# A change to a kernel

A Trainium2 kernel in Tile for eight cores. Each change is traced through the code before it is run; then its result is given, and at the end why.

## The inputs

From the reference program:

~~~python
kernel_name = 'mk_macaron_d1_jaxref_r4_eac462'
~~~

The reference program's inputs, by name, type and shape, before any split over the cores:

~~~text
L0_attn_x: bfloat16 [16, 512, 256]
L0_attn_c_attn_w: bfloat16 [768, 256]
L0_attn_c_attn_b: bfloat16 [768]
L0_attn_q2l_w: bfloat16 [32, 16]
L0_attn_q2l_b: bfloat16 [32]
L0_attn_kv2l_w: bfloat16 [32, 16]
L0_attn_kv2l_b: bfloat16 [32]
L0_attn_l2o_w: bfloat16 [16, 32]
L0_attn_l2o_b: bfloat16 [16]
L0_attn_wqk_w: bfloat16 [32, 32]
L0_attn_wqk_b: bfloat16 [32]
L0_attn_cproj_w: bfloat16 [256, 256]
L0_attn_cproj_b: bfloat16 [256]
L0_ffn_wg: bfloat16 [64, 256]
L0_ffn_shared_w1: bfloat16 [1536, 256]
L0_ffn_shared_w2: bfloat16 [256, 768]
L0_ffn_expert_w1: bfloat16 [64, 1536, 256]
L0_ffn_expert_w2: bfloat16 [64, 256, 768]
~~~

## The kernel

This version passes the check below. Parts that the changes do not touch are left out, as marked.

~~~python
from contextlib import ExitStack, contextmanager
from itertools import chain
import numpy as np
import concourse.bass as bass
from concourse import mybir
from concourse.kernels.custom_comms import mesh
G8 = [list(range(8))]
A = mybir.AluOpType
AF = mybir.ActivationFunctionType
AX = mybir.AxisListType
BF, FH, F32, I32 = mybir.dt.bfloat16, mybir.dt.float16, mybir.dt.float32, mybir.dt.int32
CAP = 160
SC = 32 ** -0.5
NROW = 10240
PIECES = []
for _h in range(2):
    _e, _k = 4 * _h, 5 * _h
    PIECES += [(_k, _e, 0, 128, 0), (_k + 1, _e, 128, 32, 0), (_k + 1, _e + 1, 0, 32, 32), (_k + 1, _e + 1, 32, 64, 64),
               (_k + 2, _e + 1, 96, 64, 0), (_k + 2, _e + 2, 0, 64, 64), (_k + 3, _e + 2, 64, 64, 0),
               (_k + 3, _e + 2, 128, 32, 64), (_k + 3, _e + 3, 0, 32, 96), (_k + 4, _e + 3, 32, 128, 0)]
CHUNKS = [(0, 3), (3, 5), (5, 7), (7, 8), (8, 10)]
def input_shard_spec():
    s = ("core_a", "core_b", "hbm")
    return {"L0_ffn_expert_w1": (s, None, None), "L0_ffn_expert_w2": (s, None, None)}
def _consts():
# ... lines 26 to 34 left out
    E = np.zeros((32, 512), np.float16)
# ... lines 36 to 53 left out
    def row(slot, r):
        for k0, k1 in CHUNKS:
            if slot < k1 * 128:
                return k0 * 1024 + r * (k1 - k0) * 128 + slot - k0 * 128
# ... lines 58 to 61 left out
        for k0, _ in CHUNKS:
# ... lines 63 to 65 left out
    c["rowc"] = np.tile(NROW - rb, (128, 1)).astype(np.float32)
    c["rthr"] = np.tile(thr, (128, 1)).astype(np.float32)
    c["rjmp"] = np.tile(jmp, (128, 1)).astype(np.float32)
    c["iota"] = np.tile(np.arange(512), (128, 1)).astype(np.float16)
    k = np.arange(10)
    c["rvec"] = ((k[None] * 128 + p[:, None]) % 160).astype(np.float32)
    T = np.arange(64)
# ... lines 73 to 76 left out
def kernel(tc, ins, outs):
# ... lines 78 to 82 left out
    V, S, P_ = nc.vector, nc.scalar, nc.gpsimd
    const = tc.sbuf_pool(name="const", bufs=1)
    with const as cp, ExitStack() as es:
        sp = es.enter_context(tc.sbuf_pool(name="sp0", bufs=1))
        cb = es.enter_context(tc.sbuf_pool(name="cb0", bufs=1, reuse_waits="tile"))
        wps = ExitStack()
        wp = wps.enter_context(tc.sbuf_pool(name="wprep", bufs=1, reuse_waits="tile"))
        PP, T = {}, {}
        def use(a, b=None, s=None, v=None):
            T.update(A=a, B=b or a, S=s or a, V=v or b or a)
        @contextmanager
        def banks(name, **bufs):
            with tc.psum_pool(name=name, bufs=1, reuse_waits="tile") as pool:
                PP.update(pool=pool, bufs=bufs)
                yield
        def bank(kind, dt=F32):
            t = T[kind]
            return PP["pool"].tile([128, 512 if dt == F32 else 1024], dt, name="ps", tag=t, bufs=PP["bufs"][t])
        def psA():
            return bank("A"), bank("A")
        def psB(dt=F32):
            return bank("B", dt)
        X = cp.tile([128, 8, 256], F32, name="X")
        xv = i["x"].rearrange("(u r) (l p) c -> p r u l c", r=8, p=128)
        wgT = cp.tile([128, 2, 64], BF, name="wgT")
        C = {}
        CONST = _consts()
        WP = ("E", "mqk", "m16", "m32", "E16")
        def load_consts(pool, names, dt, nm, q):
            npdt = np.float32 if dt == F32 else np.float16
            w = sum(CONST[n].shape[1] for n in names)
            pk = np.zeros((128, w), npdt)
            t = pool.tile([128, w], dt, name="c_" + nm)
            o = 0
            for n in names:
                h, k = CONST[n].shape
                pk[:h, o:o + k] = CONST[n]
                C[n] = t[0:h, o:o + k]
                o += k
            q.dma_start(out=t[:], in_=nc.inline_tensor(pk, name="k_" + nm)[:, :])
        idf = cp.tile([128, 128], F32, name="idf")
        P_.memset(idf[:], 0.0)
        P_.affine_select(idf[:], idf[:], [[-1, 128]], A.not_equal, 1.0, base=0, channel_multiplier=1)
        idb = cp.tile([128, 128], BF, name="idb")
        V.tensor_copy(idb[:], idf[:])
        idh = cp.tile([128, 128], FH, name="idh")
        V.tensor_copy(idh[:], idf[:])
        C["identf"], C["ident"] = idf[:], idh[:]
        Xb = [wp.tile([128, 8, 256], BF, name="Xb")]
        wgn = cp.tile([64, 256], BF, name="wgn")
# ... lines 133 to 137 left out
        sw1 = cp.tile([128, 2, 1536], BF, name="sw1")
        sw2 = cp.tile([128, 6, 256], BF, name="sw2")
        cpT = cp.tile([128, 2, 256], BF, name="cpT")
        w1T = cp.tile([128, 8, 2, 1536], BF, name="w1T")
        w2T = cp.tile([128, 8, 6, 256], BF, name="w2T")
        def load_weights():
            nc.sync.dma_start_transpose(sw1[:], i["shared_w1"][:, :])
            nc.sync.dma_start_transpose(sw2[:], i["shared_w2"][:, :])
            nc.sync.dma_start_transpose(cpT[:], i["cproj_w"][:, :])
            for e in range(8):
                nc.sync.dma_start_transpose(w1T[:, e], i["expert_w1"][e])
                nc.sync.dma_start_transpose(w2T[:, e], i["expert_w2"][e])
        nh = cp.tile([128, 16], F32, name="nh")
        V.memset(nh[:], -0.5)
        def layernorm(pool, xs, n, name):
            st = pool.tile([128, n, 6], F32, name="st" + name, bufs=2)
            mv = pool.tile([128, n, 2], F32, name="mv" + name, bufs=2)
            for l in range(n):
                V.bn_stats(st[:, l, :], xs(l))
                V.bn_aggr(mv[:, l, :], st[:, l, :])
            V.tensor_scalar(mv[:, :, 1], mv[:, :, 1], 1e-5, None, A.add)
            P_.tensor_tensor(mv[:, :, 1], mv[:, :, 1], nh[:, 0:n], A.pow)
            return mv
        grpf = cp.tile([128, 8], F32, name="grpf")
# ... lines 162 to 167 left out
        xnd = [nc.dram_tensor(f"xnd{u}", [512, 256], FH) for u in range(2)]
        xall = nc.dram_tensor("xall", [8192, 256], FH)
        yall = [nc.dram_tensor(f"yall{z}", [NROW + 128, 256], FH) for z in range(2)]
        ones = cp.tile([128, 128], FH, name="ones")
        P_.memset(ones[:], 1.0)
        on64 = cp.tile([64, 64], F32, name="on64")
        P_.memset(on64[:], 1.0)
        ngt = [cp.tile([1, 4], I32, name=f"ng{z}") for z in range(2)]
        ngf = [cp.tile([1, 1], F32, name=f"ngf{z}") for z in range(2)]
        neg1 = cp.tile([128, 128], BF, name="neg1")
        P_.memset(neg1[:], -1.0)
        cmask = cp.tile([128, 768], BF, name="cmask")
# ... lines 180 to 182 left out
        V1 = [cp.tile([128, 4, 16, 17], BF, name=f"V1{j}") for j in range(2)]
        for j in range(2):
            P_.memset(V1[j][:, :, :, 16:17], 1.0)
        kxf = cp.tile([1, 1], F32, name="kxf")
        LATE = 2
        def xr(z, u, l):
            return X[:, u * 4 + l, :]
        def route_half(z, u, rp, xnT, Gm, send, gates=True, early=None):
            mv = layernorm(rp, (lambda l: Xb[0][:, u * 4 + l, :]) if z == 0 else (lambda l: xr(z, u, l)), 4, "f")
            xn = rp.tile([128, 4, 256], F32, name="xn")
            for l in range(4):
                V.tensor_scalar(xn[:, l, :], Xb[0][:, u * 4 + l, :] if z == 0 else xr(z, u, l), mv[:, l, 0:1], mv[:, l, 1:2], A.subtract, A.mult)
            if z == 1 and gates:
                xnh = rp.tile([128, 4, 256], FH, name="xnh")
# ... lines 197 to 202 left out
            xlT = rp.tile([128, 2, 512], FH, name="xlT")
# ... lines 204 to 216 left out
            lg = rp.tile([128, 4, 64], F32, name="lg")
            m8 = rp.tile([128, 4, 8], F32, name="m8")
# ... lines 219 to 221 left out
            ex = rp.tile([128, 4, 64], F32, name="ex")
            mk = rp.tile([128, 4, 64], F32, name="mk")
# ... lines 224 to 226 left out
            zs = rp.tile([128, 4, 2], F32, name="zs")
# ... lines 228 to 238 left out
        cpb = cp.tile([1, 256], BF, name="cpb")
        Wq = cp.tile([128, 2, 2, 512], FH, name="Wq")
        Wk = cp.tile([128, 2, 2, 512], FH, name="Wk")
        Wv = cp.tile([128, 2, 256], FH, name="Wv")
        BDw = cp.tile([128, 128], FH, name="BDw")
        bq = cp.tile([128, 8], F32, name="bq")
        bk = cp.tile([128, 8], F32, name="bk")
        bw = cp.tile([128, 1], F32, name="bw")
        yb = cp.tile([128, 2], F32, name="yb")
        def fold_loads(wp):
# ... lines 249 to 251 left out
            w.cw = wp.tile([128, 6, 256], BF, name="cw")
            nc.sync.dma_start(out=w.cw[:], in_=i["c_attn_w"].rearrange("(j p) c -> p j c", p=128))
            w.cb = wp.tile([128, 6], BF, name="cb")
            nc.sync.dma_start(out=w.cb[:], in_=i["c_attn_b"].rearrange("(j p) -> p j", p=128))
            w.raw = {}
            for n, src, shape in (("q2", i["q2l_w"][:, :], (32, 16)), ("kv2", i["kv2l_w"][:, :], (32, 16)),
                                  ("wqk", i["wqk_w"][:, :], (32, 32)), ("l2o", i["l2o_w"].rearrange("o l -> l o"), (32, 16))):
                w.raw[n] = wp.tile(list(shape), BF, name="r0" + n)
                nc.sync.dma_start(out=w.raw[n][:], in_=src)
            w.bcol = {}
            for n, ln in (("q2l_b", 32), ("kv2l_b", 32), ("wqk_b", 32), ("l2o_b", 16)):
                w.bcol[n] = wp.tile([ln, 1], BF, name="b" + n)
# ... lines 264 to 266 left out
        def fold_weights(w):
            wp, cw, cb, bcol = w.pool, w.cw, w.cb, w.bcol
            def rep(n):
                h, k = w.raw[n].shape
                r = wp.tile([h, 128 // k, k], BF, name="r1" + n)
                V.tensor_copy(r[:], w.raw[n][:].unsqueeze(1).to_broadcast([h, 128 // k, k]))
                return r[:].rearrange("l a d -> l (a d)")
            q2, kv2, wqk, l2oT = rep("q2"), rep("kv2"), rep("wqk"), rep("l2o")
            def blockdiag(lhsT, rhs, mask, n, w):
                ps = psB()
                mm(ps[:, :w], lhsT, rhs, start=True, stop=True)
                t = wp.tile([128, w], FH, name="bd" + n)
                k = mask.shape[1]
                V.tensor_tensor(t[:].rearrange("p (a b) -> p a b", b=k), ps[:, :w].rearrange("p (a b) -> p a b", b=k),
                                mask.unsqueeze(1).to_broadcast([128, w // k, k]), A.mult)
                return t
# ... lines 283 to 315 left out
        def swiglu(out, t, x1, x2):
            S.activation(t, x2, AF.Silu)
            V.tensor_tensor(out, x1, t, A.mult)
        def shared(z, u, sp, xnT, dst):
            act = sp.tile([128, 6, 512], FH, name="sact")
            for f in range(6):
                ps = psA()
                for v in (1, 0):
                    for cc in range(2):
                        mm(ps[v][:], sw1[:, cc, (f + 6 * v) * 128:(f + 6 * v) * 128 + 128], xnT[:, cc, :], start=cc == 0, stop=cc == 1)
                sl = sp.tile([128, 512], FH, name="sl", bufs=2)
                swiglu(act[:, f, :], sl[:], ps[0][:], ps[1][:])
                yield
            for l in range(4):
                ps = psB()
                for f in range(6):
                    mm(ps[:, 0:256], act[:, f, l * 128:l * 128 + 128], sw2[:, f, :], start=f == 0, stop=f == 5)
                V.scalar_tensor_tensor(dst(l), ps[:, 0:256], 0.5, xr(z, u, l), A.mult, A.add)
                yield
        def invert(z, rp, Ga, r):
            U = len(Ga)
            nt, ngr = 32 * U, 4 * U
            Gv = [g.rearrange("p r (l e) -> p r l e", e=64) for g in Ga]
            Go = rp.tile([128, 8, nt], FH, name="Go")
            for u in range(U):
                V.tensor_copy(Go[:, :, u * 32:u * 32 + 32].rearrange("p e (r l) -> p r l e", l=4), Gv[u][:, :, :, bass.ds(pid * 8, 8)])
            Mo = rp.tile([128, 8, nt], FH, name="Mo")
            V.tensor_scalar(Mo[:].rearrange("p e t -> p (e t)"), Go[:].rearrange("p e t -> p (e t)"), 0.0, None, A.is_gt)
            Xr = rp.tile([nt, 8, 260], FH, name="Xr")
# ... lines 345 to 357 left out
            bs = rp.tile([nt, 2, 8], F32, name="bs")
# ... lines 359 to 361 left out
            oh = rp.tile([nt, 8, CAP], FH, name="oh", tag="oh")
            oh2 = rp.tile([nt, 8, CAP], FH, name="oh2", tag="oh2")
# ... lines 364 to 369 left out
            cols = rp.tile([128, 10, 3], F32, name="cols")
            pcn = rp.tile([128, 10], F32, name="pcn")
            for k in range(10):
# ... lines 373 to 377 left out
                rr = rp.tile([128, 1], F32, name="rr", bufs=2)
                V.tensor_tensor(rr[:], C["rvec"][:, k:k + 1], ps[:, 256:257], A.subtract)
                jk = rp.tile([128, 128], FH, name="jk", bufs=2)
                V.tensor_scalar(jk[:], ps[:, 0:128], rr[:], 0.0, A.is_le, A.add, accum_out=pcn[:, k:k + 1])
                jk2 = rp.tile([128, 128], FH, name="jk2", bufs=2)
                V.scalar_tensor_tensor(jk2[:], C["iota"][:, 0:128], pcn[:, k:k + 1], ps[:, 128:256], A.is_equal, A.mult, accum_out=r.wsl[:, k:k + 1])
                tk = rp.tile([128, 1], F32, name="tk", bufs=2)
# ... lines 385 to 388 left out
            for u in range(U):
                for h in range(4):
                    Ma = rp.tile([128, 8, 64], FH, name="Ma", bufs=2)
                    V.tensor_scalar(Ma[:].rearrange("p (r l) e -> p r (l e)", r=2), Ga[u][:, h * 2:h * 2 + 2, :], 0.0, None, A.is_gt)
                    for t in range(8):
                        T = u * 32 + h * 8 + t
                        mm(ps[0:64, T:T + 1], Ma[:, t, :], ones[:, 0:1], start=True, stop=True)
            yield
            cnt = rp.tile([64, nt], F32, name="cnt")
            V.tensor_copy(cnt[:], ps[0:64, 0:nt])
            cum = rp.tile([64, nt], F32, name="cum")
            V.tensor_tensor_scan(cum[:], on64[:, 0:nt], cnt[:], 0.0, A.mult, A.add)
            full = rp.tile([64, ngr], FH, name="full")
# ... lines 402 to 405 left out
            need = rp.tile([1, 8], F32, name="need")
# ... lines 407 to 411 left out
            r.Mg = Mg = r.pool.tile([128, ngr, 64], FH, name="Mg")
            for u in range(U):
                V.tensor_scalar(Mg[:, u * 4:u * 4 + 4, :].unsqueeze(2), Ga[u].rearrange("p (j s) f -> p j s f", s=2)[:, :, bass.ds(pid // 4, 1), bass.ds(pid % 4 * 64, 64)], 0.0, None, A.is_gt)
            r.bse = bse = r.pool.tile([64, ngr], F32, name="bse")
# ... lines 416 to 418 left out
        def rows(z, rp, r):
            Mg, bse = r.Mg, r.bse
            n = Mg.shape[1]
            if n == 4:
                t = rp.tile([128, 4, 256], F32, name="rt")
                pg, v1, hi, kk_ = [t[:, j, :].rearrange("p (g e) -> p g e", g=n) for j in range(4)]
            else:
                t = [cb.tile([128, 2, 512], F32, name="rt", tag="yc", bufs=2) for _ in range(2)]
                pg, v1, hi, kk_ = [t[j // 2][:, j % 2, :].rearrange("p (g e) -> p g e", g=n) for j in range(4)]
            k8 = rp.tile([128, n, 8], F32, name="k8")
            Db = rp.tile([64, n, 64], FH, name="Db", tag="esl", bufs=2)
            V.tensor_tensor(Db[:], C["ident"][0:64, 0:64].unsqueeze(1).to_broadcast([64, n, 64]), bse[:].unsqueeze(2).to_broadcast([64, n, 64]), A.mult)
            ps = psB()
            mm(ps[:, 0:n * 64], C["triX"], Mg[:].rearrange("p g e -> p (g e)"), start=True, stop=False)
            mm(ps[:, 0:n * 64], ones[0:64, :], Db[:].rearrange("p g e -> p (g e)"), start=False, stop=True)
            S.copy(pg, ps[:, 0:n * 64].rearrange("p (g e) -> p g e", g=n))
            yield
            V.scalar_tensor_tensor(v1, pg, float(CAP), Mg[:], A.is_lt, A.mult)
            yield
            V.tensor_tensor(hi, pg, C["rthr"].unsqueeze(1).to_broadcast([128, n, 64]), A.is_ge)
            yield
            V.tensor_tensor(hi, hi, C["rjmp"].unsqueeze(1).to_broadcast([128, n, 64]), A.mult)
            yield
            V.tensor_tensor(kk_, C["rowc"].unsqueeze(1).to_broadcast([128, n, 64]), pg, A.subtract)
            yield
            V.tensor_tensor(kk_, kk_, hi, A.subtract)
            yield
            V.tensor_tensor(kk_, kk_, v1, A.mult)
            yield
            for g in range(n):
                V.max(k8[:, g, :], kk_[:, g, :])
            V.tensor_scalar(r.rows[:, 0:n].rearrange("p g k -> p (g k)"), k8[:].rearrange("p g k -> p (g k)"), -1.0, float(NROW), A.mult, A.add)
            if z == 1:
                kf = rp.tile([128, 2], FH, name="kf")
                V.tensor_scalar(kf[:], k8[:, 2:4, LATE], 0.0, None, A.is_gt)
                ps = psB()
                mm(ps[0:1, 0:2], ones[:, 0:1], kf[:], start=True, stop=True)
                V.tensor_reduce(kxf[:], ps[0:1, 0:2], AX.X, A.add)
                V.tensor_scalar(ngt[1][:, 1:2], kxf[:], 0.5, None, A.is_gt)
        def experts(z, fp, r, tags=("c", "d"), fill="d", flags=lambda: None, other=None):
            xgT = fp.tile([128, 2, 1280], FH, name="xgT")
            xgs = {}
            def norm(k0, n):
                mv = layernorm(fp, lambda l: xgs[k0 + l][:], n, f"g{n}")
                for l in range(n):
                    xh = fp.tile([128, 256], FH, name="xgh", bufs=5)
                    V.tensor_scalar(xh[:], xgs[k0 + l][:], mv[:, l, 0:1], mv[:, l, 1:2], A.subtract, A.mult)
                    xgs[k0 + l] = xh
            def tr(k):
                ps = psB(FH)
                for cc in range(2):
                    nc.tensor.transpose(ps[:, cc * 128:cc * 128 + 128], xgs[k][:, cc * 128:cc * 128 + 128], C["ident"])
                V.tensor_copy(xgT[:, :, k * 128:k * 128 + 128], ps[:, 0:256].rearrange("p (a b) -> p a b", a=2))
            src = i["x"].rearrange("b t c -> (b t) c") if z == 0 else xall[:, :]
            for k in range(10):
                xgs[k] = fp.tile([128, 256], BF if z == 0 else FH, name="xg", bufs=10)
                P_.indirect_dma_start(xgs[k][:], None, src, bass.IndirectOffsetOnAxis(ap=r.idx[:, k:k + 1], axis=0))
                if z == 1:
                    tr(k)
# ... lines 478 to 484 left out
            zr = fp.tile([1, 256], FH, name="zr", tag="cm", bufs=2)
# ... lines 486 to 489 left out
            ysl = fp.tile([128, 10, 256], FH, name="ysl")
            yT = fp.tile([128, 2, 1280], FH, name="yT")
            ya = yall[z][0:NROW, :]
            nx = len(other.outs) if other else 0
            with tc.collective(replica_groups=G8, shared_outs=[ya] + (other.outs if other else []), sems=len(CHUNKS) + nx) as cc:
                if other:
                    other.start(cc, cc.sems[len(CHUNKS):])
                rw = rows(z, fp, r)
                eact = {}
                incs = []
                done = 0
                def second(e):
                    nonlocal done
                    ps = psB()
                    for h in range(2):
                        for f in range(6):
                            mm(ps[:, h * CAP:h * CAP + CAP], w2T[:, e, f, h * 128:h * 128 + 128], eact[e][:, f, :], start=f == 0, stop=f == 5)
                    V.tensor_copy(yT[:, :, e * CAP:e * CAP + CAP], ps[:, 0:2 * CAP].rearrange("p (h c) -> p h c", h=2))
                    while done < 10 and (done + 1) * 128 <= (e + 1) * CAP:
                        ps = psB(FH)
                        for h in range(2):
                            nc.tensor.transpose(ps[:, h * 128:h * 128 + 128], yT[:, h, done * 128:done * 128 + 128], C["ident"])
                        S.activation(ysl[:, done, :], ps[:, 0:256], AF.Copy, scale=r.wsl[:, done:done + 1])
                        done += 1
                        for j, (k0, k1) in enumerate(CHUNKS):
                            if done == k1:
                                dst = yall[z][k0 * 1024:k1 * 1024, :].rearrange("(r k p) c -> p r k c", k=k1 - k0, p=128)
                                incs.append((cc.sems[j], cc.remote_dma_broadcast_einops(
                                    dst, ysl[:, k0:k1, :], remote_sem=cc.sems[j], repeat="R p k c -> S p R k c"), dst))
                for e in range(8):
                    act = fp.tile([128, 6, CAP], FH, name="eact", bufs=3)
                    eact[e] = act
                    for f3 in range(2):
# ... lines 523 to 528 left out
                        sl = fp.tile([128, 3 * CAP], FH, name="esl", tag="esl", bufs=2)
# ... lines 530 to 533 left out
                    if e == 3 and other:
                        other.middle(cc)
                    if e == 6:
                        run(rw)
                        flags()
                    if e:
                        second(e - 1)
                second(7)
                if other:
                    other.end(cc)
                for sem, inc, dst in incs:
                    cc.wait_inc(sem, inc, acquire=[dst])
        def gather(z, r, yg, g, ks, k0=0):
            for k in ks:
                P_.indirect_dma_start(yg[:, k - k0, :], None, yall[z][:, :], bass.IndirectOffsetOnAxis(ap=r.rows[:, g, k:k + 1], axis=0))
        def total(parts):
            ps = psB()
            for k, t in enumerate(parts):
                last = mm(ps[:, 0:256], C["ident"], t, start=k == 0, stop=k == len(parts) - 1)
            return ps, last.ins
        def combine(z, r, g, emit):
            yg = cb.tile([128, 8, 256], FH, name="yg", tag="yc", bufs=2)
            gather(z, r, yg, g, range(8))
            ps, _ = total([yg[:, k, :] for k in range(8)])
            cm = cb.tile([128, 256], BF if z else FH, name="cm", bufs=2)
            if z == 0:
                V.tensor_scalar(cm[:], ps[:, 0:256], 0.5, None, A.mult)
            else:
                bt = cb.tile([128, 256], BF, name="bt")
                nc.sync.dma_start(out=bt[:], in_=out[bass.ds(pid * 128 + g * 1024, 128), :])
                V.scalar_tensor_tensor(cm[:], ps[:, 0:256], 0.5, bt[:], A.mult, A.add)
            ca = cb.tile([128, 8, 256], BF if z else FH, name="ca", tag="yc", bufs=2)
            gates_all(ca[:], cm[:])
            emit(g, ca)
        def add_own(g, ca):
            u = g // 4
            xl = X[:, 4 * u:4 * u + 4, :].rearrange("p l c -> p (l c)")
            src = ca[:].rearrange("p (s l) c -> p s (l c)", s=2)[:, bass.ds(pid % 2, 1), :].rearrange("p s f -> p (s f)")
            V.scalar_tensor_tensor(xl, src, grpf[:, g:g + 1], xl, A.mult, A.add)
        def attn_in(E, xin):
            mv = layernorm(E.ap, xin, 4, "a")
            xh = E.ap.tile([128, 4, 256], FH, name="xh")
# ... lines 576 to 589 left out
        def attn(E, x, bad, segs=((0, 1, 2, 3),)):
# ... lines 591 to 593 left out
            H = {}
            def stage_a(hg):
                jt, ii = hg // 2, hg % 2
                qf = E.ap.tile([128, 512], FH, name="qf", bufs=2)
                kr = E.KR[hg % len(E.KR)]
                kf = E.ap.tile([128, 512], FH, name="kf")
                for W, b, isq in ((Wq, bq, True), (Wk, bk, False)):
                    ta = E.ap.tile([128, 2, 512], FH, name="ta", bufs=E.tb)
# ... lines 602 to 617 left out
                if not safe:
                    jk = E.ap.tile([128, 512], FH, name="qk", tag="xh")
                    acc = E.ap.tile([128, 1], F32, name="acc", bufs=2)
                    ab = E.ap.tile([128, 1], BF, name="ab", bufs=2)
                    nb = E.ap.tile([128, 1], F32, name="nb", bufs=3)
# ... lines 623 to 630 left out
                ngm = E.ap.tile([128, 4, 4, 32], FH, name="ngm")
                P_.memset(ngm[:].rearrange("p a b c -> p (a b c)"), 0.0)
                mx = E.ap.tile([128, 4, 4], F32, name="mx")
                for qt in range(4):
# ... lines 635 to 640 left out
                    for hh in range(4):
                        jk = E.ap.tile([128, 512], FH, name="jkm", tag="xh")
                        V.tensor_tensor_reduce(jk[:, 0:w], pss[hh][:, 0:w], cmask[:, 640 - w:640], 1.0, -3e38, A.add, A.max, accum_out=mx[:, qt, hh:hh + 1])
                V.tensor_scalar(ngm[:, :, :, 0:4], mx[:].unsqueeze(2).to_broadcast([128, 4, 4, 4]), -1.0, None, A.mult)
                ngT = E.ap.tile([128, 512], FH, name="ngT")
# ... lines 646 to 674 left out
            def av(hg):
# ... lines 676 to 682 left out
                if not safe:
                    ok = E.ap.tile([128, 2, 16], F32, name="ok", bufs=2)
# ... lines 685 to 687 left out
                rec = E.ap.tile([128, 4, 4], F32, name="rec", bufs=2)
# ... lines 689 to 691 left out
            PT = {}
# ... lines 693 to 709 left out
            yT = E.ap.tile([128, 2, 512], FH, name="yT", tag="xh")
# ... lines 711 to 722 left out
            if not safe:
                gh = E.ap.tile([128, 4], FH, name="gh")
# ... lines 725 to 729 left out
        def routing(z, fp):
            r = K()
            r.pool = fp
            r.idx = fp.tile([128, 10], I32, name=f"idx{z}")
            r.wsl = fp.tile([128, 10], F32, name=f"wsl{z}")
            r.rows = fp.tile([128, 8, 8], I32, name=f"rows{z}")
            return r
        def nested(ng, g, f, most=8, more=None):
            with tc.If(ng > g):
                if g == most:
                    more()
                else:
                    f(g)
                    if g < 7:
                        nested(ng, g + 1, f, most, more)
        def run(*gens):
            last = None
            for g in gens:
                for last in g:
                    pass
            return last
# ... lines 751 to 753 left out
        bad = cp.tile([1, 2], F32, name="bad")
        def env(j, pool, ap):
            E = K()
            E.ap, E.V1, E.nh, E.tb, E.KR = ap, V1[j], 4, 2, []
            E.pt = lambda p: E.ap.tile([128, 2, 1280], BF, name="PT", bufs=3)
            E.xT = pool.tile([128, 2, 512], FH, name=f"xT{j}")
            E.ysb = pool.tile([128, 4, 16, 16], FH, name=f"ysb{j}")
            E.good = pool.tile([128, 4], F32, name=f"good{j}")
            return E
        def keys(pool, n):
            kr = [pool.tile([128, 4, 512], FH, name=f"kr{j}") for j in range(n)]
            for k in kr:
                V.memset(k[:].rearrange("p h t -> p (h t)"), 0.0)
            return kr
        def gates_all(out, src):
            mesh.tile_mesh_allgather_device(tc, out, src, "R p f -> S p R f", replica_groups=G8)
        bt8 = cb.tile([128, 8, 256], BF, name="bt8")
        bx = {}
        def base(u):
            if u == 0:
                xs = cb.tile([128, 8, 256], BF, name="xs", tag="yc", bufs=2)
                P_.memset(xs[:].rearrange("p a c -> p (a c)"), 0.0)
                dst = lambda l: xs[:, bass.ds(pid % 2 * 4 + l, 1), :].rearrange("p a c -> p (a c)")
                bx[0] = xs
            else:
                xo = cb.tile([128, 4, 256], BF, name="xo", tag="yc", bufs=2)
                dst = lambda l: xo[:, l, :]
                bx[1] = xo
            yield from shared(1, u, sp, xnT[u], dst)
        def exchange0():
            mesh.tile_mesh_alltoall_device(tc, bt8[:], bx[0][:], replica_groups=G8)
        def exchange1():
            xo = bx[1]
            ov = out[4096:8192, :].rearrange("(r l p) c -> p r l c", r=8, l=4)
            for h in range(2):
                cx = cb.tile([128, 8, 2, 256], BF, name="cx", tag="ca2")
                mesh.tile_mesh_allgather_device(tc, cx[:].rearrange("p r l c -> p r (l c)"), xo[:, 2 * h:2 * h + 2, :].rearrange("p l c -> p (l c)"),
                                                "R p f -> S p R f", replica_groups=G8)
                for l in range(2):
                    nc.sync.dma_start(out=ov[:, :, 2 * h + l, :], in_=cx[:, :, l, :])
        def slow(z, r):
            with tc.sbuf_pool(name="sg", bufs=1) as r.pool:
                with tc.sbuf_pool(name="sG", bufs=1) as rg:
                    Gm = rg.tile([128, 2, 256], FH, name="Gm")
                    G2 = rg.tile([128, 8, 512], FH, name="G2")
                    with tc.sbuf_pool(name="sr", bufs=1) as rp:
                        if z == 0:
                            Xb[0] = rp.tile([128, 8, 256], BF, name="Xb")
                            for u in range(2):
                                nc.sync.dma_start(out=Xb[0][:, 4 * u:4 * u + 4, :], in_=xv[:, bass.ds(pid, 1), u, :, :].rearrange("p r l c -> p (r l) c"))
                        for u in range(2):
                            route_half(z, u, rp, xnT[u], Gm[:, u, :], lambda: None)
                    gates_all(G2[:], Gm[:].rearrange("p u f -> p (u f)"))
                    with tc.sbuf_pool(name="si", bufs=1) as rp:
                        run(invert(z, rp, [G2[:, :, u * 256:u * 256 + 256] for u in range(2)], r))
                with tc.sbuf_pool(name="se", bufs=1) as fp:
                    run(experts(z, fp, r))
        xnT = [sp.tile([128, 2, 512], FH, name=f"xnT{u}") for u in range(2)]
        xbk = nc.dram_tensor("xbk", [128, 2048], F32)
        def backup(u):
            nc.sync.dma_start(out=xbk[:, u * 1024:u * 1024 + 1024], in_=X[:, 4 * u:4 * u + 4, :].rearrange("p l c -> p (l c)"))
        r = r0 = routing(0, sp)
        Ea = env(0, sp, cb)
        with banks("p0", c=4, d=2, f=2):
            use("c")
            with tc.sbuf_pool(name="rg0", bufs=1) as rg:
                Gm = rg.tile([128, 256], FH, name="Gm")
                G2 = rg.tile([128, 8, 256], FH, name="G2")
                with tc.sbuf_pool(name="ra0", bufs=1, reuse_waits="tile") as rp:
                    ps = psB(BF)
                    for cc in range(2):
# ... lines 825 to 833 left out
                for u in range(2):
                    P_.tensor_copy(X[:, 4 * u:4 * u + 4, :], Xb[0][:, 4 * u:4 * u + 4, :])
                with tc.sbuf_pool(name="rb0", bufs=1, reuse_waits="tile") as rp:
                    use("c")
                    run(invert(0, rp, [G2[:]], r))
# ... lines 839 to 841 left out
                    with low(), tc.issue_after(r.last.ins):
                        run(shared(0, 1, sp, xnT[1], xb))
                        attn_in(Ea, xb)
            with tc.sbuf_pool(name="ex0", bufs=1, reuse_waits="tile") as fp:
                use("c", "d")
                run(experts(0, fp, r, fill="f"))
# ... lines 848 to 851 left out
        with banks("p1", s=4, m=2, f=2):
            with tc.sbuf_pool(name="ap", bufs=1, reuse_waits="tile") as ap:
                Ea.ap, Ea.KR = ap, keys(ap, 2)
                ata = attn(Ea, xb, bad[:, 0:1], ((0, 1), (2,), (3,)))
                def some_attn(k):
                    use("m", s="s")
                    for _ in range(k):
                        if next(ata, None) == "pause":
                            break
                    use("f")
                cm = cb.tile([128, 2, 256], FH, name="cm2")
                ca = cb.tile([128, 8, 2, 256], FH, name="ca2", tag="ca2")
                yg = [cb.tile([128, 8, 256], FH, name="yg", tag="yc", bufs=2) for g in range(2)]
# ... lines 865 to 867 left out
                with tc.collective(replica_groups=G8, shared_outs=[ca[:]], sems=1) as cc:
# ... lines 869 to 877 left out
                    inc = cc.remote_dma_broadcast_einops(ca[:], cm[:], remote_sem=cc.sems[0], repeat="R p g f -> S p R g f")
                    cc.wait_inc(cc.sems[0], inc, acquire=[ca[:]])
                own = cp.tile([128, 1], F32, name="own")
                V.tensor_tensor(own[:], grpf[:, 0:1], grpf[:, 1:2], A.add)
# ... lines 882 to 897 left out
            Gm = rg.tile([128, 256], FH, name="Gm")
            G2 = rg.tile([128, 8, 256], FH, name="G2")
            use("m")
            with tc.sbuf_pool(name="ra1", bufs=1, reuse_waits="tile") as rp:
                xa = xall[0:4096, :].rearrange("(r l p) c -> p r l c", l=4, p=128)
                blk = ExitStack()
                K2 = K()
                def early(xnh):
                    K2.cc = cc = blk.enter_context(tc.collective(replica_groups=G8, shared_outs=[xa, G2[:]], sems=2))
                    K2.inc = cc.remote_dma_broadcast_einops(xa, xnh[:], remote_sem=cc.sems[0], repeat="R p l c -> S p R l c")
                def send():
                    cc = K2.cc
                    inc = cc.remote_dma_broadcast_einops(G2[:], Gm[:], remote_sem=cc.sems[1], repeat="R p f -> S p R f")
                    cc.wait_inc(cc.sems[1], inc, acquire=[G2[:]])
                    cc.wait_inc(cc.sems[0], K2.inc, acquire=[xa])
                    blk.close()
                last = route_half(1, 0, rp, xnT[0], Gm[:], send, early=early)
            use("f")
            Ea.ap, Ea.KR, Ea.nh, Ea.tb = ap2, keys(ap2, 1), 2, 1
            Ea.pt = lambda p: (cb, sp)[p % 2].tile([128, 2, 1280], BF, name="PT", tag=("yc", "sact")[p % 2], bufs=2 - p % 2)
            with low():
                run(ata)
        with banks("p3", c=4, d=2, f=2):
            with rgs:
                with tc.sbuf_pool(name="ra2", bufs=1, reuse_waits="tile") as rp:
                    use("f")
                    with low(), tc.issue_after(last):
                        route_half(1, 1, rp, xnT[1], None, None, gates=False)
                        run(base(1))
                with tc.sbuf_pool(name="rb1", bufs=1, reuse_waits="tile") as rp:
# ... lines 928 to 932 left out
                    with low():
                        fl = sp.tile([128, 2], FH, name="fl")
                        P_.memset(fl[:], 0.0)
                        V.tensor_copy(fl[0:1, :], bad[:])
                        fla = sp.tile([128, 8, 2], FH, name="fla")
                        gates_all(fla[:], fl[:])
                        sl = sp.tile([1, 4], F32, name="slo")
# ... lines 940 to 945 left out
            with tc.sbuf_pool(name="ex1", bufs=1, reuse_waits="tile") as fp:
                use("c", "d")
                def flags():
                    V.tensor_tensor(sl[:, 2:3], sl[:, 1:2], kxf[:], A.max)
                    V.tensor_copy(ngt[1][:, 2:4], sl[:, 1:3])
                    r.anyf = nc.values_load(ngt[1][0:1, 3:4], min_val=0, max_val=128)
                o = K()
                cx = fp.tile([128, 8, 4, 256], BF, name="cx1")
                o.outs = [cx[:], bt8[:]]
                def start(cc, sems):
                    o.incs = [(sems[0], cc.remote_dma_broadcast_einops(cx[:].rearrange("p r l c -> p r (l c)"), bx[1][:].rearrange("p l c -> p (l c)"),
                                                                       remote_sem=sems[0], repeat="R p f -> S p R f"), cx[:]),
                              (sems[1], cc.remote_dma_broadcast_einops(bt8[:], bx[0][:], remote_sem=sems[1], rearrange="R P S F -> S P R F"), bt8[:])]
                def middle(cc):
                    sem, inc, dst = o.incs[0]
                    cc.wait_inc(sem, inc, acquire=[dst])
                    ov = out[4096:8192, :].rearrange("(r l p) c -> p r l c", r=8, l=4)
                    for l in range(4):
                        nc.sync.dma_start(out=ov[:, :, l, :], in_=cx[:, :, l, :])
                def end(cc):
                    sem, inc, dst = o.incs[1]
                    cc.wait_inc(sem, inc, acquire=[dst])
                o.start, o.middle, o.end = start, middle, end
                run(experts(1, fp, r, fill="f", flags=flags, other=o))
        with tc.sbuf_pool(name="cb1", bufs=1, reuse_waits="tile") as fp, banks("p4", c=4, m=2, d=2):
            def store(g, ca):
                for s in range(2):
                    (nc.sync, nc.scalar)[s].dma_start(out=out[g * 1024 + s * 512:g * 1024 + s * 512 + 512, :].rearrange("(l p) c -> p l c", p=128),
                                                      in_=ca[:, s * 4:s * 4 + 4, :])
            use("d")
            one = lambda g: combine(1, r, g, store)
            extra = fp.tile([128, 2, 256], FH, name="extra")
            V.memset(extra[:].rearrange("p g c -> p (g c)"), 0.0)
            with tc.If(r.anyf > 0):
                redo = nc.values_load(ngt[1][0:1, 2:3], min_val=0, max_val=1)
                with tc.If(redo > 0):
                    V.tensor_copy(ngt[1][:, 3:4], sl[:, 0:1])
                    again = nc.values_load(ngt[1][0:1, 3:4], min_val=0, max_val=1)
                    with tc.If(again > 0):
# ... lines 985 to 989 left out
                        def more():
                            slow(0, r0)
                            use("c", "d")
                            ng2 = nc.values_load(ngt[0][0:1, 0:1], min_val=1, max_val=8)
                            nested(ng2, 4, own)
                        nested(ng, 2, own, 4, more)
                        with tc.sbuf_pool(name="ap3", bufs=1) as ap:
                            E = env(0, ap, ap)
                            E.KR = keys(ap, 1)
                            E.pt = lambda p: ap.tile([128, 2, 1280], BF, name="PT", bufs=2)
                            use("m", s="c")
                            for x in (xb, x0):
                                attn_in(E, x)
                                run(attn(E, x, None))
                        with tc.sbuf_pool(name="sr", bufs=1) as rp:
                            for u in range(2):
                                route_half(1, u, rp, xnT[u], None, None, gates=False)
                        run(base(1))
                        exchange1()
                        run(base(0))
                        exchange0()
                    use("c", "d")
# ... lines 1012 to 1015 left out
                with tc.If(kx > 0):
                    for g in (2, 3):
                        ye = cb.tile([128, 8, 256], FH, name="ye", tag="yc", bufs=2)
                        gather(1, r, ye, g, range(LATE, 8), LATE)
                        ps, _ = total([ye[:, k, :] for k in range(8 - LATE)])
                        S.copy(extra[:, g - 2, :], ps[:, 0:256])
                nested(ng, 4, one)
            bt = bt8[:].rearrange("p (g s) c -> p g s c", s=2)[:, :, bass.ds(pid // 4, 1), :].rearrange("p g s c -> p (g s) c")
            cab = cb.tile([128, 2, 8, 256], BF, name="cab", tag="ca2")
            ca = [fp.tile([128, 8, 256], BF, name=f"ca{g}") for g in range(2)] + [cab[:, j] for j in range(2)]
            shape = lambda g: ca[g][:] if g < 2 else ca[g]
            cm = fp.tile([128, 4, 256], BF, name="cm4")
            with tc.collective(replica_groups=G8, shared_outs=[shape(g) for g in range(4)], sems=4) as cc:
                incs = {}
                def fetch(g):
                    if g < 2:
                        yg = cb.tile([128, 8, 256], FH, name="yg", tag="yc", bufs=2)
                        gather(1, r, yg, g, range(8))
                        parts = [yg[:, k, :] for k in range(8)]
                    else:
                        yl = fp.tile([128, LATE, 256], FH, name="yl", bufs=2)
                        gather(1, r, yl, g, range(LATE))
                        parts = [yl[:, k, :] for k in range(LATE)] + [extra[:, g - 2, :]]
                    ps, _ = total(parts)
                    V.scalar_tensor_tensor(cm[:, g, :], ps[:, 0:256], 0.5, bt[:, g, :], A.mult, A.add)
                def send(g):
                    incs[g] = cc.remote_dma_broadcast_einops(shape(g), cm[:, g, :], remote_sem=cc.sems[g], repeat="R p f -> S p R f")
                def arrive(g):
                    cc.wait_inc(cc.sems[g], incs[g], acquire=[shape(g)])
                    store(g, shape(g))
                fetch(2)
                fetch(3)
                fetch(0)
                send(2)
                send(3)
                fetch(1)
                send(0)
# ... lines 1053 to 1058 left out
~~~

## The check

Each version is built for the chip and then run in the instruction-level simulator with its race detector on. The run must end, and the outputs must be finite and agree with the reference within bounds. A version can fail by a data race, a semaphore race, a deadlock, NaN or inf, wrong values, a read of memory that it has not written, or a refusal by the build. The simulator fills memory that was never written with NaN and refuses most reads of bytes that still belong to an earlier tile. Tile gives a tile its slot at its first write; tiles of one tag take their slots in the order in which the code first writes them, while other ready work may be reordered; a deadlock over slots is found when the kernel is built.

## Change 1, to the kernel above

~~~diff
--- before.py
+++ after.py
@@ -455,7 +455,7 @@
                 mm(ps[0:1, 0:2], ones[:, 0:1], kf[:], start=True, stop=True)
                 V.tensor_reduce(kxf[:], ps[0:1, 0:2], AX.X, A.add)
                 V.tensor_scalar(ngt[1][:, 1:2], kxf[:], 0.5, None, A.is_gt)
-        def experts(z, fp, r, tags=("c", "d"), fill="d", flags=lambda: None, other=None):
+        def experts(z, fp, r, tags=("c", "d"), fill="d", flags=lambda: None, other=None, nxg=10):
             xgT = fp.tile([128, 2, 1280], FH, name="xgT")
             xgs = {}
             def norm(k0, n):
@@ -471,7 +471,7 @@
                 V.tensor_copy(xgT[:, :, k * 128:k * 128 + 128], ps[:, 0:256].rearrange("p (a b) -> p a b", a=2))
             src = i["x"].rearrange("b t c -> (b t) c") if z == 0 else xall[:, :]
             for k in range(10):
-                xgs[k] = fp.tile([128, 256], BF if z == 0 else FH, name="xg", bufs=10)
+                xgs[k] = fp.tile([128, 256], BF if z == 0 else FH, name="xg", bufs=nxg)
                 P_.indirect_dma_start(xgs[k][:], None, src, bass.IndirectOffsetOnAxis(ap=r.idx[:, k:k + 1], axis=0))
                 if z == 1:
                     tr(k)
@@ -492,8 +492,6 @@
             ya = yall[z][0:NROW, :]
             nx = len(other.outs) if other else 0
             with tc.collective(replica_groups=G8, shared_outs=[ya] + (other.outs if other else []), sems=len(CHUNKS) + nx) as cc:
-                if other:
-                    other.start(cc, cc.sems[len(CHUNKS):])
                 rw = rows(z, fp, r)
                 eact = {}
                 incs = []
@@ -531,8 +529,6 @@
                         if e:
                             next(rw, None)
                     yield
-                    if e == 3 and other:
-                        other.middle(cc)
                     if e == 6:
                         run(rw)
                         flags()
@@ -540,9 +536,11 @@
                         second(e - 1)
                 second(7)
                 if other:
-                    other.end(cc)
+                    other.start(cc, cc.sems[-1])
                 for sem, inc, dst in incs:
                     cc.wait_inc(sem, inc, acquire=[dst])
+                if other:
+                    other.end(cc)
         def gather(z, r, yg, g, ks, k0=0):
             for k in ks:
                 P_.indirect_dma_start(yg[:, k - k0, :], None, yall[z][:, :], bass.IndirectOffsetOnAxis(ap=r.rows[:, g, k:k + 1], axis=0))
@@ -767,21 +765,17 @@
             return kr
         def gates_all(out, src):
             mesh.tile_mesh_allgather_device(tc, out, src, "R p f -> S p R f", replica_groups=G8)
-        bt8 = cb.tile([128, 8, 256], BF, name="bt8")
+        xs = cb.tile([128, 8, 256], BF, name="xs")
         bx = {}
         def base(u):
             if u == 0:
-                xs = cb.tile([128, 8, 256], BF, name="xs", tag="yc", bufs=2)
                 P_.memset(xs[:].rearrange("p a c -> p (a c)"), 0.0)
                 dst = lambda l: xs[:, bass.ds(pid % 2 * 4 + l, 1), :].rearrange("p a c -> p (a c)")
-                bx[0] = xs
             else:
                 xo = cb.tile([128, 4, 256], BF, name="xo", tag="yc", bufs=2)
                 dst = lambda l: xo[:, l, :]
                 bx[1] = xo
             yield from shared(1, u, sp, xnT[u], dst)
-        def exchange0():
-            mesh.tile_mesh_alltoall_device(tc, bt8[:], bx[0][:], replica_groups=G8)
         def exchange1():
             xo = bx[1]
             ov = out[4096:8192, :].rearrange("(r l p) c -> p r l c", r=8, l=4)
@@ -807,7 +801,7 @@
                     with tc.sbuf_pool(name="si", bufs=1) as rp:
                         run(invert(z, rp, [G2[:, :, u * 256:u * 256 + 256] for u in range(2)], r))
                 with tc.sbuf_pool(name="se", bufs=1) as fp:
-                    run(experts(z, fp, r))
+                    run(experts(z, fp, r, nxg=8))
         xnT = [sp.tile([128, 2, 512], FH, name=f"xnT{u}") for u in range(2)]
         xbk = nc.dram_tensor("xbk", [128, 2048], F32)
         def backup(u):
@@ -951,21 +945,16 @@
                     r.anyf = nc.values_load(ngt[1][0:1, 3:4], min_val=0, max_val=128)
                 o = K()
                 cx = fp.tile([128, 8, 4, 256], BF, name="cx1")
-                o.outs = [cx[:], bt8[:]]
-                def start(cc, sems):
-                    o.incs = [(sems[0], cc.remote_dma_broadcast_einops(cx[:].rearrange("p r l c -> p r (l c)"), bx[1][:].rearrange("p l c -> p (l c)"),
-                                                                       remote_sem=sems[0], repeat="R p f -> S p R f"), cx[:]),
-                              (sems[1], cc.remote_dma_broadcast_einops(bt8[:], bx[0][:], remote_sem=sems[1], rearrange="R P S F -> S P R F"), bt8[:])]
-                def middle(cc):
-                    sem, inc, dst = o.incs[0]
-                    cc.wait_inc(sem, inc, acquire=[dst])
+                o.outs = [cx[:]]
+                def start(cc, sem):
+                    o.inc = (sem, cc.remote_dma_broadcast_einops(cx[:].rearrange("p r l c -> p r (l c)"), bx[1][:].rearrange("p l c -> p (l c)"),
+                                                                 remote_sem=sem, repeat="R p f -> S p R f"))
+                def end(cc):
+                    cc.wait_inc(*o.inc, acquire=[cx[:]])
                     ov = out[4096:8192, :].rearrange("(r l p) c -> p r l c", r=8, l=4)
                     for l in range(4):
                         nc.sync.dma_start(out=ov[:, :, l, :], in_=cx[:, :, l, :])
-                def end(cc):
-                    sem, inc, dst = o.incs[1]
-                    cc.wait_inc(sem, inc, acquire=[dst])
-                o.start, o.middle, o.end = start, middle, end
+                o.start, o.end = start, end
                 run(experts(1, fp, r, fill="f", flags=flags, other=o))
         with tc.sbuf_pool(name="cb1", bufs=1, reuse_waits="tile") as fp, banks("p4", c=4, m=2, d=2):
             def store(g, ca):
@@ -1007,7 +996,6 @@
                         run(base(1))
                         exchange1()
                         run(base(0))
-                        exchange0()
                     use("c", "d")
                     slow(1, r)
                     use("d")
@@ -1020,23 +1008,25 @@
                         ps, _ = total([ye[:, k, :] for k in range(8 - LATE)])
                         S.copy(extra[:, g - 2, :], ps[:, 0:256])
                 nested(ng, 4, one)
+            bt8 = fp.tile([128, 8, 256], BF, name="bt8")
             bt = bt8[:].rearrange("p (g s) c -> p g s c", s=2)[:, :, bass.ds(pid // 4, 1), :].rearrange("p g s c -> p (g s) c")
             cab = cb.tile([128, 2, 8, 256], BF, name="cab", tag="ca2")
             ca = [fp.tile([128, 8, 256], BF, name=f"ca{g}") for g in range(2)] + [cab[:, j] for j in range(2)]
             shape = lambda g: ca[g][:] if g < 2 else ca[g]
             cm = fp.tile([128, 4, 256], BF, name="cm4")
-            with tc.collective(replica_groups=G8, shared_outs=[shape(g) for g in range(4)], sems=4) as cc:
-                incs = {}
+            with tc.collective(replica_groups=G8, shared_outs=[shape(g) for g in range(4)] + [bt8[:]], sems=5) as cc:
+                incs, parts = {}, {}
                 def fetch(g):
                     if g < 2:
                         yg = cb.tile([128, 8, 256], FH, name="yg", tag="yc", bufs=2)
                         gather(1, r, yg, g, range(8))
-                        parts = [yg[:, k, :] for k in range(8)]
+                        parts[g] = [yg[:, k, :] for k in range(8)]
                     else:
                         yl = fp.tile([128, LATE, 256], FH, name="yl", bufs=2)
                         gather(1, r, yl, g, range(LATE))
-                        parts = [yl[:, k, :] for k in range(LATE)] + [extra[:, g - 2, :]]
-                    ps, _ = total(parts)
+                        parts[g] = [yl[:, k, :] for k in range(LATE)] + [extra[:, g - 2, :]]
+                def add(g):
+                    ps, _ = total(parts[g])
                     V.scalar_tensor_tensor(cm[:, g, :], ps[:, 0:256], 0.5, bt[:, g, :], A.mult, A.add)
                 def send(g):
                     incs[g] = cc.remote_dma_broadcast_einops(shape(g), cm[:, g, :], remote_sem=cc.sems[g], repeat="R p f -> S p R f")
@@ -1045,10 +1035,16 @@
                     store(g, shape(g))
                 fetch(2)
                 fetch(3)
+                inc = cc.remote_dma_broadcast_einops(bt8[:], xs[:], remote_sem=cc.sems[4], rearrange="R P S F -> S P R F")
                 fetch(0)
+                cc.wait_inc(cc.sems[4], inc, acquire=[bt8[:]])
+                add(2)
+                add(3)
+                add(0)
                 send(2)
                 send(3)
                 fetch(1)
+                add(1)
                 send(0)
                 arrive(2)
                 arrive(3)
~~~

### Trace

1. The hunks, in order.
- `experts` gains `nxg=10`; the tag `xg` takes `bufs=nxg`.
- `other.start` leaves the head of the collective, and `other.middle(cc)` at `e == 3` goes.
- After `second(7)`: `other.start(cc, cc.sems[-1])`, then the chunk waits, then `other.end(cc)`.
- `bt8` leaves pool `cb`. `xs` becomes a tile of `cb` with its own tag instead of `yc`. `bx[0]` and `exchange0` go.
- `slow` passes `nxg=8`.
- `o.outs` shrinks to `[cx[:]]`; `start` sends `cx` only; `end` waits and stores `cx` to `out[4096:8192]`.
- In `again`, the call of `exchange0()` goes.
- `bt8` becomes a tile of `cb1`; the last collective has `sems=5`, with `bt8[:]` in its outs. `fetch` is split into `fetch` and `add`; the all-to-all of `xs` follows `fetch(3)`, and its wait follows `fetch(0)`.

2. Do eight slots for ten `xg` tiles close a cycle? Ordinary calls keep ten; only `slow` has eight. With z = 1, trip k gathers and then runs `tr(k)`. Trips 0 to 7 fill slots 0 to 7; trip 8 needs tile 0, whose last printed reader is `tr(0)`, already traced. Trip 9 needs tile 1 in the same way. These close.

3. With z = 0, the calls of `norm` are in left-out lines. `norm` reads `xgs[k0 + l]` and replaces the entry by an `xgh` tile, of which there are five. Suppose even that all gathers stand before the norms. Gather 8 then waits for tile 0, whose readers are `bn_stats` and `tensor_scalar` of its group. A group of up to five starting at 0 needs gathers 0 to 4, all within eight slots, and no result of gather 8. Its `pow` runs on GpSimd like the gathers, but it is ready work that can be ordered ahead of a gather that has no slot. The printed lines give no cycle, though the exact groups are not shown.

4. Semaphores of the expert collective. For `other`, `nx = len(other.outs)` is 1, so there are 5 + 1 = 6 semaphores. Chunks use `cc.sems[0]` to `cc.sems[4]`; `cc.sems[-1]` is index 5. No wait shares a semaphore with another transfer. For `other=None`, `nx` is 0 and index -1 is never taken. `start` now receives one semaphore, and its signature says `sem`. `o.inc = (sem, inc)` unpacks into `wait_inc(sem, inc, acquire=[cx[:]])`, which matches.

5. Can the later start deadlock across cores? Each core issues its chunk sends and then the `cx` send, and only then waits on its chunks and `cx`. No send stands behind a wait for a peer's later send. The removed `middle` wait takes its four stores with it into `end`, so every read of `cx` follows `acquire=[cx[:]]`. The removed `bt8` wait is replaced in the last collective.

6. Does `xo`, the source `bx[1]`, survive to the later send? It is a `yc` tile with two slots. In the fast path `invert` gets one G, so `ngr` = 4 and `rows` takes its `n == 4` branch, in pool `rp` and not in `yc`. A later `yc` tile that takes its slot has to wait for the release of `xo`, which depends on the broadcast that reads it. `combine` and `fetch` come after. Closed by slot release.

7. Does `xs` keep its bytes until the last collective? It has its own tag in `cb`, which stays open. `base(0)` clears all 8 × 256 columns by `P_.memset(xs[:]...)`, then `shared` writes four blocks at `pid % 2 * 4 + l`. The place of the first `base(0)` call is in left-out lines. In `again`, `run(base(0))` rewrites the same tile, and the final all-to-all reads it afterwards in program order. Dropping `exchange0()` therefore loses nothing: the single exchange carries the repaired `xs`, and every core runs it whether or not it took the branch. `base` does not assign `xs`, so the name resolves to the kernel's tile.

8. Who writes `bt8` before its first read? `bt` is only a view. The write is the all-to-all into `bt8[:]` on `cc.sems[4]`, the fifth of five; groups 0 to 3 hold the first four. `bt8[:]` is in `shared_outs`, beside the `ca` tiles of the same pool. `cc.wait_inc(cc.sems[4], inc, acquire=[bt8[:]])` precedes every `add`. Shape and pattern of the transfer, [128, 8, 256] BF with "R P S F -> S P R F", are those of the old `start`. The send of each core precedes its wait, so no ring of waits forms.

9. Slots in the last collective. `fetch(2)` and `fetch(3)` take both `yl` slots and no third `yl` follows. `fetch(0)` takes one `yc` slot. `add(2)`, `add(3)` and `add(0)` read the saved lists `parts[2]`, `parts[3]`, `parts[0]`; then `fetch(1)` takes the other slot, and `add(1)` reads it. `xs` is no longer in `yc`, so it cannot hold one. At most two `yg` are live for two slots. `xo` was released after its broadcast.

10. PSUM and operands. Each `add` calls `total`, which takes one bank of tag `d` with two slots and frees it after `scalar_tensor_tensor`. That instruction has one PSUM input, and `bt` and `cm` are in SBUF, which meets the Trainium skill's PSUM rule that a VectorE instruction takes at most one tensor input from PSUM. `send(2)` and `send(3)` follow the adds that write `cm[:, 2]` and `cm[:, 3]`; `send(0)` follows `add(0)`. The left-out tail must hold the send of group 1; `add(1)` stands before `send(0)` and so before that tail.

11. Stores to `out`. The four `cx` stores move to the end of the expert collective but stay before `combine`'s read of `out` and before `exchange1`'s rewrite in program order. They write the same rows from the same source. Dependencies on DRAM and on the `cx` tile order them, and the reuse of the `ex1` bytes by `cb1` waits for those stores.

12. Space. In `cb`, `bt8` and `xs` are both 8 × 256 × 2 = 4096 bytes, so the swap is neutral, and the `yc` slot stays at the 5120 bytes of `PT`. `cb1` grows by 4096 bytes, and the pools of `slow` and `ap3` nest inside it. `nxg=8` gives back 2 × 512 = 1024 bytes in `se` only. A total cannot be formed, because attn, invert, scores and the constants are partly left out. This remains the one open risk, toward a build refusal, with no printed line that shows an overflow.

13. Weighing. The riskiest new access is the read of `bt8` in `add(2)`, closed by the `wait_inc` on `cc.sems[4]` with `acquire=[bt8[:]]`. Lifetimes of `xs` and `xo`, the semaphore counts and the slot orders all hold. The remaining doubts are the SBUF total in the nested slow path, and behind it the unseen norm groups with eight slots. The forecast is a pass.

Verdict before the run: it passes the check (chance of passing: 81 in 100).

### Result

The version passed the check.

## Why change 1 passed

A near version deadlocked:

~~~text
concourse.bass_interp.DeadlockException: Deadlock detected!
Tile rt_8288 (needed by I-8350, InstTensorTensor from kernel.py::438) is waiting for a slot of tag 'yc' of pool 'cb0' (bufs=2); all of that tag's slots are held by rt_8287, xs_7585.
Tile eact_8570 (needed by I-8587, InstTensorTensor from kernel.py::318) is waiting for a slot of tag 'eact' (without tag= or offset=, a tile's tag is its name) of pool 'se' (bufs=3); all of that tag's slots are held by eact_8387, eact_8443, eact_8517.
[cut]
~~~

From that version to this one:

~~~diff
--- before.py
+++ after.py
@@ -766,12 +766,10 @@
         def gates_all(out, src):
             mesh.tile_mesh_allgather_device(tc, out, src, "R p f -> S p R f", replica_groups=G8)
-        bt8 = cb.tile([128, 8, 256], BF, name="bt8")
+        xs = cb.tile([128, 8, 256], BF, name="xs")
         bx = {}
         def base(u):
             if u == 0:
-                xs = cb.tile([128, 8, 256], BF, name="xs", tag="yc", bufs=2)
                 P_.memset(xs[:].rearrange("p a c -> p (a c)"), 0.0)
                 dst = lambda l: xs[:, bass.ds(pid % 2 * 4 + l, 1), :].rearrange("p a c -> p (a c)")
-                bx[0] = xs
             else:
                 xo = cb.tile([128, 4, 256], BF, name="xo", tag="yc", bufs=2)
@@ -1011,4 +1009,5 @@
                         S.copy(extra[:, g - 2, :], ps[:, 0:256])
                 nested(ng, 4, one)
+            bt8 = fp.tile([128, 8, 256], BF, name="bt8")
             bt = bt8[:].rearrange("p (g s) c -> p g s c", s=2)[:, :, bass.ds(pid // 4, 1), :].rearrange("p g s c -> p (g s) c")
             cab = cb.tile([128, 2, 8, 256], BF, name="cab", tag="ca2")
@@ -1020,5 +1019,5 @@
                 def fetch(g):
                     if g < 2:
-                        yg = cb.tile([128, 8, 256], FH, name="yg", tag="yc", bufs=2) if g else fp.tile([128, 8, 256], FH, name="yg0")
+                        yg = cb.tile([128, 8, 256], FH, name="yg", tag="yc", bufs=2)
                         gather(1, r, yg, g, range(8))
                         parts[g] = [yg[:, k, :] for k in range(8)]
@@ -1037,5 +1036,5 @@
                 fetch(2)
                 fetch(3)
-                inc = cc.remote_dma_broadcast_einops(bt8[:], bx[0][:], remote_sem=cc.sems[4], rearrange="R P S F -> S P R F")
+                inc = cc.remote_dma_broadcast_einops(bt8[:], xs[:], remote_sem=cc.sems[4], rearrange="R P S F -> S P R F")
                 fetch(0)
                 cc.wait_inc(cc.sems[4], inc, acquire=[bt8[:]])
~~~

The place most easily broken is the slow path's demand on tag `yc`. `xs` must now live until the all-to-all in the last collective, which stands after `slow(1, r)`. There `invert` gets two slices of `G2`, so `ngr` is 8 and `rows` leaves its `n == 4` branch: it takes two `rt` tiles with `tag="yc", bufs=2`. `pg` and `v1` lie in the first, `hi` and `kk_` in the second. The first is still needed when `hi` first writes the second, so both slots must be free.

`xs = cb.tile([128, 8, 256], BF, name="xs")` keeps this right: `xs` has its own tag.

The near version put `xs` in `yc` and sent `bx[0]` from the last collective. Its message shows the two slots held by rt_8287 and xs_7585, while rt_8288, needed by the InstTensorTensor I-8350, waits. `xs` is freed only by a send after the slow path, so no slot comes. The slow call is likely `slow(1, r)`, after `run(base(0))`; the message does not name it. The wait for `eact_8570` is likely a consequence; the message is cut.

The kernel before the change also kept `xs` in `yc`, but `other.start` and `exchange0()` read it before `slow(1, r)`. The rule comes from code and message: a slot is held until its tile's last access, read or write.

On a chip. No chip run of this version is shown, and a pass in the simulator leaves that open.

The trace in hindsight. The forecast was right. Steps 7 and 9 decided it: `xs` has "its own tag in `cb`" and "cannot hold" a `yc` slot. The trace did not test that against the pair of `rt` tiles: step 6 followed only the `n == 4` branch, and the `n` = 8 case was not counted.

Step 5 is false in "and only then waits on its chunks and `cx`": `wait_inc` by default executes nothing and holds no engine; this core's later accesses of the acquired buffers wait. Its finding of no ring stands.

Recounted: 6 semaphores, 4096, 5120 and 1024 bytes hold. Step 3 rested on unseen `norm` groups, step 10 on the left-out tail, step 12 on an unformed total. The pass settles the build's space and slots and the simulated order.

To carry over. When a change delays the last read of a tile past a slow path, count every tile of its tag that this path needs at once, including branches taken only for its larger shapes. If they fill the slots, giving the long-lived tile another tag is one cure.
